# A change to a kernel

A Trainium2 kernel in Tile for eight cores. Each change is traced through the code before it is run; then its result is given, and at the end why.

## The reference

~~~python
import numpy as np
import jax
import jax.numpy as jnp
def _softmax(x, axis=-1):
    return jax.nn.softmax(x, axis=axis)
def _gelu(x):
    return jax.nn.gelu(x, approximate=True)
def _silu(x):
    return jax.nn.silu(x)
def _sigmoid(x):
    return jax.nn.sigmoid(x)
def _layernorm(x, axis=-1, eps=1e-05):
    m = jnp.mean(x, axis=axis, keepdims=True)
    v = jnp.var(x, axis=axis, keepdims=True)
    return (x - m) / jnp.sqrt(v + eps)
def _scatter_add(tgt, idx, src, axis=0):
    return tgt.at[idx].add(src)
def _segment_sum(src, seg, n):
    return jax.ops.segment_sum(src, seg, n)
kernel_name = 'mk_seq_preln_d1_jaxref_r4_9e9750'
def setup_float32(seed: int=0):
    np.random.seed(seed)
    _w = jnp.asarray
    def _L0_attn_setup():
        import jax, jax.numpy as jnp
        import numpy as np
        EPS = 1e-08
        def rms_norm_multihead(x, weight):
            x32 = x.astype(jnp.float32)
            normed = x32 * jax.lax.rsqrt(jnp.mean(x32 * x32, axis=-1, keepdims=True) + EPS)
            return normed.astype(x.dtype) * weight
        key = jax.random.key(0)
        k0, k1, k2 = jax.random.split(key, 3)
        B, L, D, H = (2, 256, 256, 16)
        d = D // H
        X = jax.random.normal(k0, (B, L, D), dtype=jnp.float32)
        Wq = jax.random.normal(k1, (D, D), dtype=jnp.float32) * 0.02
        Wv = jax.random.normal(k2, (D, D), dtype=jnp.float32) * 0.02
        q_norm_w = jnp.ones((H, d), dtype=jnp.float32)
        v_norm_w = jnp.ones((H, d), dtype=jnp.float32)
        return {'X': X, 'Wq': Wq, 'Wv': Wv, 'q_norm_w': q_norm_w, 'v_norm_w': v_norm_w}
    _L0_attn_in = _L0_attn_setup()
    def _L0_ffn_setup():
        import jax, jax.numpy as jnp
        import numpy as np
        TOP_K = 4
        CAP_FACTOR = 4
        def swiglu(x, w1, w2, w3):
            return jax.nn.silu(x @ w1) * (x @ w3) @ w2
        key = jax.random.key(0)
        ks = jax.random.split(key, 8)
        B, S, D, H, E = (2, 512, 256, 128, 32)
        Hs = 2 * H
        sd = lambda *sh: 1.0 / np.sqrt(sh[-2])
        x = jax.random.normal(ks[0], (B, S, D), dtype=jnp.float32)
        Wg = jax.random.normal(ks[1], (D, E), dtype=jnp.float32) * (1.0 / np.sqrt(D))
        W1 = jax.random.normal(ks[2], (E, D, H), dtype=jnp.float32) * (1.0 / np.sqrt(D))
        W3 = jax.random.normal(ks[3], (E, D, H), dtype=jnp.float32) * (1.0 / np.sqrt(D))
        W2 = jax.random.normal(ks[4], (E, H, D), dtype=jnp.float32) * (1.0 / np.sqrt(H))
        Ws1 = jax.random.normal(ks[5], (D, Hs), dtype=jnp.float32) * (1.0 / np.sqrt(D))
        Ws3 = jax.random.normal(ks[6], (D, Hs), dtype=jnp.float32) * (1.0 / np.sqrt(D))
        Ws2 = jax.random.normal(ks[7], (Hs, D), dtype=jnp.float32) * (1.0 / np.sqrt(Hs))
        return {'x': x, 'Wg': Wg, 'W1': W1, 'W2': W2, 'W3': W3, 'Ws1': Ws1, 'Ws2': Ws2, 'Ws3': Ws3}
    _L0_ffn_in = _L0_ffn_setup()
    _d = {'L0_attn_X': _L0_attn_in['X'], 'L0_attn_Wq': _L0_attn_in['Wq'], 'L0_attn_Wv': _L0_attn_in['Wv'], 'L0_attn_q_norm_w': _L0_attn_in['q_norm_w'], 'L0_attn_v_norm_w': _L0_attn_in['v_norm_w'], 'L0_ffn_Wg': _L0_ffn_in['Wg'], 'L0_ffn_W1': _L0_ffn_in['W1'], 'L0_ffn_W2': _L0_ffn_in['W2'], 'L0_ffn_W3': _L0_ffn_in['W3'], 'L0_ffn_Ws1': _L0_ffn_in['Ws1'], 'L0_ffn_Ws2': _L0_ffn_in['Ws2'], 'L0_ffn_Ws3': _L0_ffn_in['Ws3']}
    _x0 = _d['L0_attn_X']
    _d['L0_attn_X'] = jax.random.normal(jax.random.fold_in(jax.random.key(0), 1), (2, 2048, 256), dtype=_x0.dtype)
    del _x0
    return _d
def reference_float32(L0_attn_X, L0_attn_Wq, L0_attn_Wv, L0_attn_q_norm_w, L0_attn_v_norm_w, L0_ffn_Wg, L0_ffn_W1, L0_ffn_W2, L0_ffn_W3, L0_ffn_Ws1, L0_ffn_Ws2, L0_ffn_Ws3):
    def _L0_attn_ref(X, Wq, Wv, q_norm_w, v_norm_w):
        import jax, jax.numpy as jnp
        import numpy as np
        EPS = 1e-08
        def rms_norm_multihead(x, weight):
            x32 = x.astype(jnp.float32)
            normed = x32 * jax.lax.rsqrt(jnp.mean(x32 * x32, axis=-1, keepdims=True) + EPS)
            return normed.astype(x.dtype) * weight
        B, L, D = X.shape
        H, d = q_norm_w.shape
        K = X.reshape(B, L, H, d)
        Q = rms_norm_multihead((X @ Wq.T).reshape(B, L, H, d), q_norm_w)
        V = rms_norm_multihead((X @ Wv.T).reshape(B, L, H, d), v_norm_w)
        W = jnp.cumsum(jnp.einsum('blhd,blhe->blhde', K, V), axis=1)
        out = jnp.einsum('blhd,blhde->blhe', Q, W).reshape(B, L, D)
        return out
    def _L0_ffn_ref(x, Wg, W1, W2, W3, Ws1, Ws2, Ws3):
        import jax, jax.numpy as jnp
        import numpy as np
        TOP_K = 4
        CAP_FACTOR = 4
        def swiglu(x, w1, w2, w3):
            return jax.nn.silu(x @ w1) * (x @ w3) @ w2
        B, S, D = x.shape
        E = Wg.shape[1]
        T = B * S
        xf = x.reshape(T, D)
        scores = jax.nn.softmax(xf @ Wg, axis=-1)
        weights, indices = jax.lax.top_k(scores, TOP_K)
        P = T * TOP_K
        pair_expert = indices.reshape(-1)
        pair_token = jnp.repeat(jnp.arange(T), TOP_K)
        pair_weight = weights.reshape(-1).astype(xf.dtype)
        C = CAP_FACTOR * P // E
        y = jnp.zeros_like(xf)
        for e in range(E):
            pos = jnp.nonzero(pair_expert == e, size=C, fill_value=P)[0]
            valid = pos < P
            safe = jnp.minimum(pos, P - 1)
            tok = jnp.where(valid, pair_token[safe], 0)
            w = jnp.where(valid, pair_weight[safe], 0.0)
            xg = xf[tok]
            out = swiglu(xg, W1[e], W2[e], W3[e]) * w[:, None]
            y = y.at[tok].add(out)
        z = swiglu(xf, Ws1, Ws2, Ws3)
        return (y + z).reshape(B, S, D)
    x = L0_attn_X
    x = x + _L0_attn_ref(_layernorm(x, axis=-1), L0_attn_Wq, L0_attn_Wv, L0_attn_q_norm_w, L0_attn_v_norm_w)
    x = x + _L0_ffn_ref(_layernorm(x, axis=-1), L0_ffn_Wg, L0_ffn_W1, L0_ffn_W2, L0_ffn_W3, L0_ffn_Ws1, L0_ffn_Ws2, L0_ffn_Ws3)
    return x
_drawn_inputs = setup_float32
def setup_float32(seed=0):
    import zlib
    import numpy as np
    out = dict(_drawn_inputs(seed))
    spreads = {'L0_attn_q_norm_w': (1.0, 0.2), 'L0_attn_v_norm_w': (1.0, 0.2)}
    factors = {'L0_ffn_Wg': 8.0,
     'L0_ffn_W1': 8.0,
     'L0_ffn_W2': 8.0,
     'L0_ffn_W3': 8.0,
     'L0_ffn_Ws1': 8.0,
     'L0_ffn_Ws2': 8.0,
     'L0_ffn_Ws3': 8.0}
    for name, (base, spread) in spreads.items():
        noise = np.random.default_rng([zlib.crc32(name.encode()), seed]).standard_normal(out[name].shape)
        drawn = base * np.exp(spread * noise) if base else spread * noise
        out[name] = jnp.asarray(drawn.astype(out[name].dtype))
    for name, factor in factors.items():
        out[name] = (out[name] * factor).astype(out[name].dtype)
    return out
def setup_inputs():
    return {k: jnp.asarray(v).astype(jnp.bfloat16) for k, v in setup_float32(0).items()}
def reference(**inputs):
    out = reference_float32(**{k: v.astype(jnp.float32) for k, v in inputs.items()})
    return jax.tree.map(lambda v: v.astype(jnp.bfloat16), out)
~~~

## The kernel

This version passes the check below. Parts that the changes do not touch are left out, as marked.

~~~python
import contextlib
import numpy as np
import ml_dtypes
import concourse.bass as bass
import concourse.tile as tile
from concourse import mybir
from concourse.libnrt import PhysicalAddress, get_dma_mask_from_physical, logical_to_physical_core_id
F32 = mybir.dt.float32
BF = mybir.dt.bfloat16
ACTF = mybir.ActivationFunctionType
ALU = mybir.AluOpType
AX = mybir.AxisListType
GROUPS = [list(range(8))]
E = 32
CAP = 2048.0
CJ = 32
def input_shard_spec():
    return {"L0_attn_X": ("core_a", ("core_b", "hbm"), None)}
def _consts():
    p = np.arange(128)
    ident = np.eye(128)
    causal = (p[:, None] <= p[None, :]).astype(np.float64)
    strict = (p[:, None] < p[None, :]).astype(np.float64)
    bd = (p[:, None] // 16 == p[None, :] // 16).astype(np.float64)
    ones = np.ones((128, 128))
# ... lines 26 to 37 left out
def MASK(src, dst):
    return get_dma_mask_from_physical(src, dst)
def kernel(tc: tile.TileContext, ins: dict, outs: list) -> None:
# ... lines 41 to 47 left out
    PE, ACT, DVE, POOL, SP = (mybir.EngineType.PE, mybir.EngineType.Activation, mybir.EngineType.DVE,
                              mybir.EngineType.Pool, mybir.EngineType.SP)
    with contextlib.ExitStack() as st:
        big = st.enter_context(tc.sbuf_pool(name="big", bufs=1))
        wk = st.enter_context(tc.sbuf_pool(name="wk", bufs=3))
        ps = st.enter_context(tc.psum_pool(name="ps", bufs=4))
        wb = [ps.tile([128, 512], F32, name=f"w{i}", tag=f"w{i}", bufs=1) for i in range(4)]
        turn, held = [0], set()
        def hold():
            while turn[0] % 4 in held:
                turn[0] += 1
            held.add(turn[0] % 4)
            return turn[0] % 4
        def pw(shape, dt=F32):
            while turn[0] % 4 in held:
                turn[0] += 1
            b = wb[turn[0] % 4][:]
            turn[0] += 1
            if dt != F32:
                b = b.bitcast(dt)
            if len(shape) == 3:
                return b[:, :shape[1] * shape[2]].rearrange("p (a b) -> p a b", b=shape[2])
            if len(shape) == 4:
                return b.rearrange("p (a b c) -> p a b c", b=shape[2], c=shape[3])
            return b
        def pyt(shape, dt=F32):
            return ps.tile(shape, dt, name="y", tag="y", bufs=2)
        nc.scalar.preload_act_table_set("natural_log_exp_and_others")
        x = big.tile([128, 4, 256], BF, name="x")
# ... lines 77 to 79 left out
        ca = big.tile([128, ca_np.shape[1]], BF, name="ca")
        cb = big.tile([128, cb_np.shape[1]], BF, name="cb")
        wq = big.tile([128, 2, 256], BF, name="wq")
        wv = big.tile([128, 2, 256], BF, name="wv")
        qwc = big.tile([128, 2], BF, name="qwc")
        vwb = big.tile([128, 256], BF, name="vwb")
        cm = big.tile([128, 16], F32, name="cm")
        wg = big.tile([128, 2, E], BF, name="wg")
        ws1 = big.tile([128, 2, 256], BF, name="ws1")
        ws3 = big.tile([128, 2, 256], BF, name="ws3")
        ws2 = big.tile([128, 2, 256], BF, name="ws2")
# ... lines 91 to 97 left out
        NU = 4
        wall = big.tile([128, 3, E, 256], BF, name="wall")
        wts = [wall[:, :, 8 * u:8 * u + 8, :] for u in range(NU)]
        def load_weights(u, k):
            es = slice(8 * u, 8 * u + 8)
            if k < 2:
                nc.sync.dma_start(out=wts[u][:, k, :, :].rearrange("p e (c h) -> p e c h", c=2),
                                  in_=ins["L0_ffn_W" + "13"[k]][es, :, :].rearrange("e (p c) h -> p e c h", c=2))
            else:
                nc.sync.dma_start(out=wts[u][:, 2, :, :], in_=ins["L0_ffn_W2"][es, :, :].rearrange("e p d -> p e d"))
        wload = [(u, k) for u in range(NU) for k in range(3)]
        EARLY = 4
# ... lines 110 to 113 left out
        def load_rest():
            nc.sync.dma_start(out=wg[:], in_=ins["L0_ffn_Wg"][:, :].rearrange("(p c) e -> p c e", c=2))
            nc.sync.dma_start(out=ws1[:], in_=ins["L0_ffn_Ws1"][:, :].rearrange("(p c) h -> p c h", c=2))
            nc.sync.dma_start(out=ws3[:], in_=ins["L0_ffn_Ws3"][:, :].rearrange("(p c) h -> p c h", c=2))
            nc.sync.dma_start(out=ws2[:], in_=ins["L0_ffn_Ws2"][:, :].rearrange("(c p) d -> p c d", p=128))
            for (u, k) in wload[EARLY:]:
                load_weights(u, k)
# ... lines 121 to 127 left out
        ones = cb[:, 256:384]
        st.enter_context(tc.manual_schedule(engines={PE, ACT, DVE, POOL, SP}))
        every = big.tile([128, 8, 32], BF, name="every")
        coll1 = tc.collective(replica_groups=GROUPS, shared_outs=[every[:]], sems=1)
        cc1 = coll1.__enter__()
        zer = big.tile([128, 512], BF, name="zer")
        nc.vector.memset(zer[:], 0.0)
        eps = big.tile([128, 2], F32, name="eps")
# ... lines 136 to 140 left out
        iota = big.tile([128, 4, CJ, 8], BF, name="iota")
        nc.gpsimd.iota(iota[:], pattern=[[0, 4], [1, CJ], [0, 8]], base=1, channel_multiplier=0,
                       allow_small_or_imprecise_dtypes=True)
        vwq = big.tile([128, 2, 128], BF, name="vwq")
        qeo = big.tile([128, 2, 2], F32, name="qeo")
        cmI = big.tile([128, 8, 128], BF, name="cmI")
        nc.gpsimd.tensor_tensor(out=qeo[:, :, 0], in0=qwc[:], in1=even.to_broadcast([128, 2]), op=ALU.mult)
        nc.gpsimd.tensor_tensor(out=qeo[:, :, 1], in0=qwc[:], in1=odd.to_broadcast([128, 2]), op=ALU.mult)
        stats = big.tile([128, 2, 4, 6], F32, name="stats")
        mv = big.tile([128, 2, 4, 2], F32, name="mv")
        rs = big.tile([128, 2, 4], F32, name="rs")
        nb = big.tile([128, 2, 4], F32, name="nb")
        def ln_stats(i, src, t):
            nc.vector.bn_stats(out=stats[:, i, t, :], in_=src[:, t, :])
            nc.vector.bn_aggr(out=mv[:, i, t, :], in_=stats[:, i, t, :])
        def rsqrt(dst, src, e, scale=1.0):
            nc.scalar.activation(out=dst, in_=src, func=ACTF.Ln, bias=eps[:, e:e + 1], scale=scale)
            nc.scalar.activation(out=dst, in_=dst, func=ACTF.Exp, scale=-0.5)
        def ln_rstd(i, hf):
            hs = slice(2 * hf, 2 * hf + 2)
            rsqrt(rs[:, i, hs], mv[:, i, hs, 1], 0)
        def ln_apply(i, src, dst, t, eng):
            if eng == "v":
                nc.vector.tensor_scalar(out=dst[:, t, :], in0=src[:, t, :], scalar1=mv[:, i, t, 0:1],
                                        scalar2=rs[:, i, t:t + 1], op0=ALU.subtract, op1=ALU.mult)
            else:
                nc.vector.scalar_tensor_tensor(out=nb[:, i, t:t + 1], in0=mv[:, i, t, 0:1], scalar=-1.0,
                                               in1=rs[:, i, t:t + 1], op0=ALU.mult, op1=ALU.mult)
                nc.scalar.activation(out=dst[:, t, :], in_=src[:, t, :], func=ACTF.Identity,
                                     scale=rs[:, i, t:t + 1], bias=nb[:, i, t:t + 1])
        def cp(eng, out, in_):
            if eng == "v":
                return nc.vector.tensor_copy(out=out, in_=in_)
            return nc.scalar.copy(out=out, in_=in_)
        xn = big.tile([128, 4, 256], BF, name="xn")
        wvT = big.tile([128, 2, 256], BF, name="wvT")
        wvs = big.tile([128, 2, 256], BF, name="wvs")
        wqT = big.tile([128, 2, 256], BF, name="wqT")
        xnT = big.tile([128, 2, 512], BF, name="xnT")
        qT = big.tile([128, 2, 512], BF, name="qT")
        sqT = big.tile([128, 2, 512], BF, name="sqT")
        kT = [big.tile([128, 2, 512], BF, name=f"kT{i}") for i in range(2)]
        vn = big.tile([128, 4, 256], BF, name="vn")
        rv = big.tile([128, 2, 32], F32, name="rv")
        rmsq = big.tile([128, 4, 16], F32, name="rmsq")
        rq = big.tile([128, 4, 16], F32, name="rq")
        xr = big.tile([128, 4, 256], BF, name="xr")
        Lb = [None] + [big.tile([128, 2, 128], BF, name=f"Lb{t}") for t in range(1, 4)]
        Sbd = big.tile([128, 2, 128], BF, name="Sbd")
        mine = big.tile([128, 32], BF, name="mine")
        x1 = big.tile([128, 4, 256], F32, name="x1")
        xf = big.tile([128, 4, 256], BF, name="xf")
        xfT = big.tile([128, 2, 512], BF, name="xfT")
        def flip_weight(w, wT):
            pt = pw([128, 2, 256], BF)
            for c in range(2):
                for o in range(2):
                    nc.tensor.transpose(pt[:, c, o * 128:(o + 1) * 128], w[:, o, c * 128:(c + 1) * 128], ident)
            nc.scalar.copy(out=wT[:], in_=pt[:])
        def transposes(src, hf, strided):
            pt = pw([128, 2, 256], BF)
            for c in range(2):
                for tt in range(2):
                    t = 2 * hf + tt
                    sl = src[:, t, c::2] if strided else src[:, t, c * 128:(c + 1) * 128]
                    nc.tensor.transpose(pt[:, c, tt * 128:(tt + 1) * 128], sl, ident)
            return pt
        def projT(wT, hf, alloc):
            p = alloc([128, 2, 256])
            for c in range(2):
                for k in range(2):
                    nc.tensor.matmul(p[:, c, :], lhsT=wT[:, k, c * 128:(c + 1) * 128],
                                     rhs=xnT[:, k, hf * 256:(hf + 1) * 256], start=(k == 0), stop=(k == 1))
            return p
        def pot(shape, dt=F32):
            return ps.tile(shape, dt, name="o", tag="o", bufs=2)
# ... lines 217 to 241 left out
        for hf in range(2):
            p = projT(wvT, hf, pw)
            sq = wk.tile([128, 2, 256], BF, name="sq")
# ... lines 245 to 250 left out
        for hf in range(2):
# ... lines 252 to 265 left out
        for hf in range(2):
            nc.scalar.copy(out=qT[:, :, hf * 256:(hf + 1) * 256], in_=pq[hf][:])
        for hf in range(2):
# ... lines 269 to 272 left out
        def state(n, alloc):
            pS = alloc([128, 2, 128])
            for t in range(n):
                for c in range(2):
                    nc.tensor.matmul(pS[:, c, :], lhsT=xn[:, t, c * 128:(c + 1) * 128],
                                     rhs=vn[:, t, c * 128:(c + 1) * 128], start=(t == 0 and c == 0),
                                     stop=(t == n - 1), skip_group_check=True)
            return pS
        def square_q(i):
            sl = slice(i * 256, (i + 1) * 256)
            nc.vector.tensor_tensor(out=sqT[:, :, sl], in0=qT[:, :, sl], in1=qT[:, :, sl], op=ALU.mult)
        def query_scale_mm():
            for t in range(4):
                for c in range(2):
                    nc.tensor.matmul(psq[:, t, :], lhsT=sqT[:, c, t * 128:(t + 1) * 128], rhs=hsel[c],
                                     start=(c == 0), stop=(c == 1), skip_group_check=True)
        ats, pas = {}, {}
        KEEP_WARM = ()
        def scores(k):
            score_mm(k)
            raw_mask(k)
        def fill(n):
            pf = pw([128, 512])
            for _ in range(n):
                nc.tensor.matmul(pf[:], lhsT=zer[:, 0:128], rhs=zer[:], start=True, stop=True)
        def score_mm(k):
            tp, kk = divmod(k, 8)
            c, g = divmod(kk, 4)
            pa = pw([128, 4, 128])
            if k in KEEP_WARM:
                nc.tensor.matmul(pa[:], lhsT=zer[:, 0:128], rhs=zer[:], start=True, stop=True, skip_group_check=True)
            for j in range(4):
                t, par = tp * 2 + j // 2, j % 2
                nc.tensor.matmul(pa[:, j, :],
                                 lhsT=kT[par][g * 32:(g + 1) * 32, c, t * 128:(t + 1) * 128],
                                 rhs=qT[g * 32:(g + 1) * 32, c, t * 128:(t + 1) * 128],
                                 start=True, stop=True, skip_group_check=True)
            pas[k] = pa
        def dve_mask(k):
            at = ats[k] = wk.tile([128, 4, 128], BF, name="at", bufs=14)
            nc.vector.tensor_tensor(out=at[:], in0=pas[k][:], in1=causal.unsqueeze(1).to_broadcast([128, 4, 128]),
                                    op=ALU.mult)
        def raw_mask(k):
            at = ats[k] = wk.tile([128, 4, 128], BF, name="at", bufs=14)
            raw = wk.tile([128, 4, 128], BF, name="raw", bufs=6)
            nc.scalar.copy(out=raw[:], in_=pas[k][:])
            nc.gpsimd.affine_select(out=at[:], in_=raw[:], pattern=[[0, 4], [1, 128]], base=0,
                                    channel_multiplier=-1, compare_op=ALU.is_ge, fill=0.0)
        def intra(k):
            tp, kk = divmod(k, 8)
            c, g = divmod(kk, 4)
            for j in range(4):
                t, h = tp * 2 + j // 2, c * 8 + g * 2 + j % 2
                nc.tensor.matmul(po[t][:, h * 16:(h + 1) * 16], lhsT=ats[k][:, j, :],
                                 rhs=vn[:, t, h * 16:(h + 1) * 16], start=False, stop=False, skip_group_check=True)
        def inter(t, S):
            for c in range(2):
                nc.tensor.matmul(po[t][:, c * 128:(c + 1) * 128], lhsT=qT[:, c, t * 128:(t + 1) * 128],
                                 rhs=S[:, c, :], start=False, stop=False, skip_group_check=True)
        def local_state(n):
            pS = state(n, pyt)
            nc.vector.tensor_tensor(out=Lb[n][:], in0=pS[:], in1=vwq[:], op=ALU.mult)
        po2 = [pot([128, 2, 256]) for _ in range(2)]
        po = [po2[t // 2][:, t % 2, :] for t in range(4)]
        def clear(i, n=1):
            for _ in range(n):
                nc.tensor.matmul(po2[i][:], lhsT=zer[:, 0:128], rhs=zer[:], start=True, stop=False,
                                 skip_group_check=True)
        psq = pyt([128, 4, 16])
        square_q(0)
        scores(0)
# ... lines 344 to 346 left out
        scores(2)
        pS = state(4, pyt)
        clear(0)
        scores(3)
        score_mm(4)
        query_scale_mm()
        tot = wk.tile([128, 2, 128], F32, name="tot", bufs=1)
        nc.vector.tensor_tensor(out=tot[:], in0=pS[:], in1=vwq[:], op=ALU.mult)
        with nc.allow_low_precision(reason="one nonzero term per sum"):
            nc.vector.tensor_reduce(out=mine[:].rearrange("p (c d) -> p c d", c=2),
                                    in_=tot[:].rearrange("p c (h d) -> p c d h", d=16), axis=AX.X, op=ALU.add)
        inc = cc1.remote_dma_broadcast_einops(every[:], mine[:], remote_sem=cc1.sems[0], repeat="R p f -> S p R f")
        cc1.wait_inc(cc1.sems[0], inc, acquire=[every[:]])
        coll1.__exit__(None, None, None)
        nc.sync.dma_start(out=wts[1][0:1, 1, 0, 0:1], in_=every[0:1, 0, 0:1])
        load_rest()
        def residual(i, eng):
            ts_ = slice(2 * i, 2 * i + 2)
            eng.tensor_tensor(out=xr[:, ts_, :].rearrange("p t (h d) -> p (t h) d", d=16),
                                    in0=x[:, ts_, :].rearrange("p t (h d) -> p (t h) d", d=16),
                                    in1=rmsq[:, ts_, :].rearrange("p t h -> p (t h)").unsqueeze(2)
                                    .to_broadcast([128, 32, 16]), op=ALU.mult)
        def add_residual(i):
            nc.tensor.matmul(po2[i][:], lhsT=ident, rhs=xr[:, 2 * i:2 * i + 2, :], start=False, stop=False,
                             skip_group_check=True)
        def query_scale():
            nc.scalar.activation(out=rq[:], in_=psq[:], func=ACTF.Ln, bias=eps[:, 1:2], scale=1.0 / 16)
            nc.scalar.activation(out=rmsq[:], in_=rq[:], func=ACTF.Exp, scale=0.5)
            nc.scalar.activation(out=rq[:], in_=rq[:], func=ACTF.Exp, scale=-0.5)
        def incoming():
            psin = pyt([128, 32])
            for r in range(8):
                nc.tensor.matmul(psin[:], lhsT=cmI[:, r, :], rhs=every[:, r, :], start=(r == 0), stop=(r == 7))
            nc.vector.tensor_tensor(
                out=Sbd[:].rearrange("p c (h d) -> p c h d", d=16),
                in0=bd.rearrange("p (h d) -> p h d", d=16).unsqueeze(1).to_broadcast([128, 2, 8, 16]),
                in1=psin[:].rearrange("p (c d) -> p c d", c=2).unsqueeze(2).to_broadcast([128, 2, 8, 16]),
                op=ALU.mult)
        query_scale()
        dve_mask(4)
        clear(0)
        scores(5)
        scores(6)
        clear(1)
        residual(0, nc.vector)
        local_state(1)
# ... lines 393 to 397 left out
        dve_mask(7)
        clear(1)
        add_residual(0)
        inter(1, Lb[1])
        inter(0, Sbd)
        inter(1, Sbd)
        for k in (5, 6, 7):
            intra(k)
# ... lines 406 to 408 left out
        def settle(ts_):
            for t in ts_:
                nc.vector.tensor_tensor(out=x1[:, t, :].rearrange("p (h d) -> p h d", d=16),
                                        in0=po[t].rearrange("p (h d) -> p h d", d=16),
                                        in1=rq[:, t, :].unsqueeze(2).to_broadcast([128, 16, 16]), op=ALU.mult)
        def settle_stats(ts_):
            for t in ts_:
                nc.vector.bn_stats(out=stats[:, 1, t, :], in_=x1[:, t, :])
            for t in ts_:
                nc.vector.bn_aggr(out=mv[:, 1, t, :], in_=stats[:, 1, t, :])
        wgp = big.tile([128, 2, 4, 8], BF, name="wgp")
        top = big.tile([128, 4, 8], F32, name="top")
        msk = big.tile([128, 4, E], BF, name="msk")
        rm = big.tile([128, 4, E], BF, name="rm")
        G = [big.tile([128, 4, CJ, 8], BF, name=f"G{t}") for t in range(4)]
        xg = [big.tile([128, 2, 2, 4, CJ, 8], BF, name=f"xg{h}") for h in range(2)]
        nmax = big.tile([128, 4], F32, name="nmax")
        sume = big.tile([128, 4], F32, name="sume")
        ex = big.tile([128, 4, E], F32, name="ex")
        hsh = [big.tile([128, 2, 256], BF, name=f"hsh{k}") for k in range(2)]
        plr = [None, None]
        def exps(hf):
            for t in (2 * hf, 2 * hf + 1):
                nc.scalar.activation(out=ex[:, t, :], in_=plr[hf][:, t % 2, :], func=ACTF.Exp,
                                     bias=nmax[:, t:t + 1], accum_out=sume[:, t:t + 1])
        def choose_logits(hf):
            ts_ = (2 * hf, 2 * hf + 1)
            hs = slice(2 * hf, 2 * hf + 2)
            plr[hf] = pyt([128, 2, E])
            lgt = plr[hf]
            for t in ts_:
                for c in range(2):
                    nc.tensor.matmul(lgt[:, t % 2, :], lhsT=xfT[:, c, t * 128:(t + 1) * 128],
                                     rhs=wgp[:, c, :, :].rearrange("p i g -> p (i g)"),
                                     start=(c == 0), stop=(c == 1), skip_group_check=True)
            for t in ts_:
                nc.vector.max(out=top[:, t, :], in_=lgt[:, t % 2, :])
            nc.vector.tensor_scalar(out=nmax[:, hs], in0=top[:, hs, 0], scalar1=-1.0, scalar2=None, op0=ALU.mult)
            exps(hf)
            nc.vector.tensor_tensor(out=msk[:, hs, :], in0=lgt[:], in1=top[:, hs, 3:4].to_broadcast([128, 2, E]),
                                    op=ALU.is_ge)
        def choose_rank(hf):
            hs = slice(2 * hf, 2 * hf + 2)
            prk = pyt([128, 2, E])
            nc.tensor.matmul(prk[:], lhsT=strict, rhs=msk[:, hs, :], start=True, stop=True, skip_group_check=True)
            nc.vector.scalar_tensor_tensor(out=rm[:, hs, :], in0=prk[:], scalar=1.0, in1=msk[:, hs, :],
                                           op0=ALU.add, op1=ALU.mult)
        def onehot(t, eng):
            eng.tensor_tensor(
                out=G[t][:], in0=rm[:, t, :].rearrange("p (i g) -> p i g", g=8).unsqueeze(2)
                .to_broadcast([128, 4, CJ, 8]), in1=iota[:], op=ALU.is_equal)
        gps = {}
        def gather_mm(t, ns=range(4)):
            for n in ns:
                c, k = divmod(n, 2)
                gps[t, n] = pw([128, 512])
                nc.tensor.matmul(gps[t, n][:], lhsT=xf[:, t, c::2],
                                 rhs=G[t][:, 2 * k:2 * k + 2, :, :].rearrange("p i j g -> p (i j g)"),
                                 start=True, stop=True, skip_group_check=True)
        def gather_out(t, n, eng):
            c, k = divmod(n, 2)
            cp(eng, xg[t // 2][:, c, t % 2, 2 * k:2 * k + 2, :, :].rearrange("p i j g -> p (i j g)"), gps[t, n][:])
        def gather(t, engs):
            for n in range(4):
                gather_mm(t, (n,))
                gather_out(t, n, engs[n])
        def shared_in(hf, pg, pu):
            sl = slice(hf * 256, (hf + 1) * 256)
            for (p_, w_) in ((pg, ws1), (pu, ws3)):
                for k in range(2):
                    for c in range(2):
                        nc.tensor.matmul(p_[:, k, :], lhsT=w_[:, c, k * 128:(k + 1) * 128], rhs=xfT[:, c, sl],
                                         start=(c == 0), stop=(c == 1), skip_group_check=True)
            return pg, pu
        def shared_act(hf, pg, pu):
            s = wk.tile([128, 2, 256], BF, name="s")
            nc.scalar.activation(out=s[:], in_=pg[:], func=ACTF.Silu)
            nc.vector.tensor_tensor(out=hsh[hf][:], in0=s[:], in1=pu[:], op=ALU.mult)
        def shared_out(hf):
            for t in (2 * hf, 2 * hf + 1):
                for k in range(2):
                    nc.tensor.matmul(po[t], lhsT=hsh[hf][:, k, (t % 2) * 128:(t % 2 + 1) * 128], rhs=ws2[:, k, :],
                                     start=False, stop=False, skip_group_check=True)
        nc.gpsimd.tensor_copy(out=wgp[:].rearrange("p c i g -> p c g i"),
                              in_=wg[:].rearrange("p c (g i) -> p c g i", i=4))
# ... lines 494 to 497 left out
        dve_mask(12)
        clear(1, 2)
        ln_rstd(1, 0)
        scores(13)
        ln_apply(1, x1, xf, 1, "a")
        score_mm(14)
        score_mm(15)
        raw_mask(15)
        local_state(2)
        add_residual(1)
        ln_apply(1, x1, xf, 0, "v")
        dve_mask(14)
        clear(0, 2)
        pt0 = transposes(xf, 0, True)
        cp("v", xfT[:, 0, 0:256], pt0[:, 0, :])
        cp("a", xfT[:, 1, 0:256], pt0[:, 1, :])
        local_state(3)
        for k in (8, 9, 10):
            intra(k)
        choose_logits(0)
        inter(2, Sbd)
        inter(3, Sbd)
        inter(2, Lb[2])
        inter(3, Lb[3])
        choose_rank(0)
        onehot(0, nc.vector)
        for k in range(11, 16):
            intra(k)
        settle((2, 3))
        settle_stats((2, 3))
        kept = hold()
        sh0 = shared_in(0, po2[0], wb[kept][:].rearrange("p (a b) -> p a b", b=256))
        gather_mm(0, (0, 1, 2))
        gather_out(0, 0, "a")
        gather_out(0, 1, "a")
        ln_rstd(1, 1)
        gather_mm(0, (3,))
        onehot(1, nc.vector)
        gather_out(0, 2, "a")
        ln_apply(1, x1, xf, 2, "v")
        ln_apply(1, x1, xf, 3, "v")
        gather_out(0, 3, "a")
        clear(1)
        gather_mm(1, (0,))
        gather_out(1, 0, "v")
        pt1 = transposes(xf, 1, True)
        cp("a", xfT[:, 0, 256:512], pt1[:, 0, :])
        cp("v", xfT[:, 1, 256:512], pt1[:, 1, :])
        gather_mm(1, (1, 2))
        gather_out(1, 1, "a")
        choose_logits(1)
        choose_rank(1)
        gather_mm(1, (3,))
        gather_out(1, 2, "v")
        gather_out(1, 3, "v")
        held.discard(kept)
        shared_act(0, *sh0)
        clear(1)
        cnt = big.tile([128, E], F32, name="cnt")
        cntall = big.tile([128, 8, E], F32, name="cntall")
        wf = big.tile([128, 4, E], F32, name="wf")
        wfb = big.tile([128, 4, E], BF, name="wfb")
        onehot(2, nc.vector)
        onehot(3, nc.vector)
        pc = pyt([128, 4, E])
        nc.tensor.matmul(pc[:], lhsT=ones, rhs=msk[:], start=True, stop=True, skip_group_check=True)
        cts = big.tile([128, 4, E], F32, name="cts")
        nc.vector.tensor_copy(out=cts[:], in_=pc[:])
        nc.vector.tensor_reduce(out=cnt[:], in_=cts[:].rearrange("p t e -> p e t"), axis=AX.X, op=ALU.add)
        nc.vector.reciprocal(out=sume[:], in_=sume[:])
        with tc.collective(replica_groups=GROUPS, shared_outs=[cntall[:]], sems=1) as cc:
            inc = cc.remote_dma_broadcast_einops(cntall[:], cnt[:], remote_sem=cc.sems[0], repeat="R p f -> S p R f")
            cc.wait_inc(cc.sems[0], inc, acquire=[cntall[:]])
        base = big.tile([128, 5, E], F32, name="base")
        most = big.tile([128, 2], F32, name="most")
        over = big.tile([128, 1], mybir.dt.int32, name="over")
        nc.vector.tensor_reduce(out=most[:, 0:1], in_=cts[:].rearrange("p t e -> p (t e)"), axis=AX.X, op=ALU.max)
        nc.vector.tensor_scalar(out=over[:], in0=most[:, 0:1], scalar1=float(CJ), scalar2=None, op0=ALU.is_gt)
        wo = big.tile([128, 4, E], F32, name="wo")
        so = big.tile([128, 512], BF, name="so")
        ho = big.tile([128, 512], BF, name="ho")
        def spill():
            pg, pu, py = pw([128, 512]), pw([128, 512]), pyt([128, 2, 256])
            for t in range(4):
                nc.vector.scalar_tensor_tensor(
                    out=wo[:, t, :].rearrange("p (g i) -> p i g", i=4), in0=rm[:, t, :].rearrange("p (i g) -> p i g", g=8),
                    scalar=float(CJ), in1=wfb[:, t, :].rearrange("p (i g) -> p i g", g=8), op0=ALU.is_gt, op1=ALU.mult)
            with tc.For_i(0, E) as e:
                for (p_, k) in ((pg, 0), (pu, 1)):
                    for c in range(2):
                        nc.tensor.matmul(p_[:], lhsT=wall[:, k, bass.ds(e, 1), c * 128:(c + 1) * 128],
                                         rhs=xfT[:, c, :], start=(c == 0), stop=(c == 1))
                nc.scalar.activation(out=so[:], in_=pg[:], func=ACTF.Silu)
                nc.vector.tensor_tensor(out=ho[:], in0=so[:], in1=pu[:], op=ALU.mult)
                for t in range(4):
                    nc.tensor.matmul(py[:, t % 2, :], lhsT=ho[:, t * 128:(t + 1) * 128], rhs=wall[:, 2, bass.ds(e, 1), :],
                                     start=True, stop=True, skip_group_check=True)
                    nc.vector.scalar_tensor_tensor(out=x1[:, t, :], in0=py[:, t % 2, :],
                                                   scalar=wo[:, t, bass.ds(e, 1)], in1=x1[:, t, :],
                                                   op0=ALU.mult, op1=ALU.add)
        def capacity():
            nc.gpsimd.tensor_tensor(out=ex[:], in0=ex[:], in1=msk[:], op=ALU.mult)
            nc.gpsimd.tensor_tensor(out=wf[:], in0=ex[:], in1=sume[:].unsqueeze(2).to_broadcast([128, 4, E]),
                                    op=ALU.mult)
            tmp2 = wk.tile([128, 8, E], F32, name="tmp2", bufs=1)
            nc.vector.tensor_tensor(out=tmp2[:], in0=cntall[:],
                                    in1=cm[:, 8:16].unsqueeze(2).to_broadcast([128, 8, E]), op=ALU.mult)
            nc.vector.tensor_reduce(out=base[:, 0, :], in_=tmp2[:].rearrange("p r f -> p f r"), axis=AX.X, op=ALU.add)
            for t in range(3):
                nc.gpsimd.tensor_tensor(out=base[:, t + 1, :], in0=base[:, t, :], in1=cts[:, t, :], op=ALU.add)
            nc.gpsimd.tensor_tensor(out=base[:, 0:4, :], in0=base[:, 0:4, :], in1=rm[:], op=ALU.add)
            nc.vector.scalar_tensor_tensor(out=wfb[:], in0=base[:, 0:4, :], scalar=CAP, in1=wf[:], op0=ALU.is_le,
                                           op1=ALU.mult)
        Gw = [big.tile([128, 4, CJ, 8], BF, name=f"Gw{t}") for t in range(4)]
        GwT = big.tile([128, 4, 8, 128], BF, name="GwT")
        ysb = [big.tile([128, NU, 2, 2, 256], BF, name=f"ysb{h}") for h in range(2)]
        def weigh(t):
            nc.gpsimd.tensor_tensor(
                out=Gw[t][:], in0=G[t][:], in1=wfb[:, t, :].rearrange("p (i g) -> p i g", g=8).unsqueeze(2)
                .to_broadcast([128, 4, CJ, 8]), op=ALU.mult)
        def flip(t):
            pt = pw([128, 8, 128], BF)
            gw = Gw[t][:].rearrange("p i j g -> p (i j g)")
            for g in range(8):
                nc.tensor.transpose(pt[:, g, :], gw[:, g::8], ident)
            cp("v" if t % 2 else "a", GwT[:, t, :, :], pt[:])
        def ffn_in(hf, u):
            pg, pu = pw([128, 2, 4, 64]), pw([128, 2, 4, 64])
            for (p_, k) in ((pg, 0), (pu, 1)):
                for gg in range(2):
                    for i in range(4):
                        for c in range(2):
                            nc.tensor.matmul(p_[:, gg, i, :],
                                             lhsT=wall[:, k, 8 * u + 4 * gg + i, c * 128:(c + 1) * 128],
                                             rhs=xg[hf][:, c, :, i, :, 2 * u + gg],
                                             start=(c == 0), stop=(c == 1), skip_group_check=True)
            s = wk.tile([128, 2, 4, 64], BF, name="s")
            nc.scalar.activation(out=s[:], in_=pg[:], func=ACTF.Silu)
            hh = wk.tile([128, 2, 4, 64], BF, name="hh")
            nc.vector.tensor_tensor(out=hh[:], in0=s[:], in1=pu[:], op=ALU.mult)
            return hh
        def ffn_out(hf, u, hh):
            for gg in range(2):
                py = pyt([128, 2, 256])
                for tt in range(2):
                    for i in range(4):
                        nc.tensor.matmul(py[32 * i:32 * i + 32, tt, :], lhsT=hh[:, gg, i, tt * 32:(tt + 1) * 32],
                                         rhs=wts[u][:, 2, 4 * gg + i, :], start=True, stop=True, skip_group_check=True)
                cp("v" if gg and u % 2 else "a", ysb[hf][:, u, gg, :, :], py[:])
        o = [big.tile([128, 256], BF, name=f"o{t}") for t in range(4)]
        allo = [big.tile([128, 8, 256], BF, name=f"allo{t}") for t in range(4)]
        rows = out_rows.rearrange("(r t p) d -> t p r d", t=4, p=128)
        phys = [[logical_to_physical_core_id(lg, n4, trn_type="TRN2") for lg in range(128)] for n4 in range(2)]
        n_arms = 128 if phys[0] == phys[1] else 512
        def scatter(t):
            hf, tt = t // 2, t % 2
            for u in range(NU):
                for gg in range(2):
                    nc.tensor.matmul(po[t], lhsT=GwT[:, t, 2 * u + gg, :], rhs=ysb[hf][:, u, gg, tt, :], start=False,
                                     stop=(u == NU - 1 and gg == 1), skip_group_check=True)
            nc.vector.tensor_tensor(out=o[t][:], in0=po[t], in1=x1[:, t, :], op=ALU.add)
        def ship(ts_):
            with tc.collective(replica_groups=GROUPS, shared_outs=[allo[t][:] for t in ts_], sems=len(ts_)) as cc:
                for arm in tc.SwitchCoreId([POOL, SP], n=n_arms):
                    lgc = arm.logical % 128
                    me = lgc % 8
# ... lines 664 to 667 left out
                                      routing_id=dst.rid, dma_engine_mask=MASK(ph[lgc], ph[lgc - me]))
                    if me == 0:
                        for k, t in enumerate(ts_):
                            n = sum(bin(MASK(ph[lgc + r], ph[lgc])).count("1") for r in range(8))
                            cc.wait_inc(cc.sems[k], n, acquire=[allo[t][:]])
                            nc.sync.dma_start(out=rows[t], in_=allo[t][:])
        hh = ffn_in(0, 0)
        clear(0)
        gather_mm(2)
        gather_out(2, 0, "v")
        gather_out(2, 1, "v")
        shared_out(0)
        gather_out(2, 2, "v")
        gather_out(2, 3, "a")
        h2 = ffn_in(0, 1)
        ffn_out(0, 0, hh)
        hh = h2
        sh = shared_in(1, pw([128, 2, 256]), pw([128, 2, 256]))
        shared_act(1, *sh)
        capacity()
        flag = nc.values_load(over[0:1, 0:1], engines=[PE, ACT, DVE, POOL, SP], min_val=0, max_val=1)
        for t in range(4):
            weigh(t)
        h2 = ffn_in(0, 2)
        ffn_out(0, 1, hh)
        hh = h2
        gather(3, "avav")
        shared_out(1)
        h2 = ffn_in(0, 3)
        ffn_out(0, 2, hh)
        hh = h2
        h2 = ffn_in(1, 0)
        ffn_out(0, NU - 1, hh)
        hh = h2
        flip(0)
        h2 = ffn_in(1, 1)
        flip(1)
        ffn_out(1, 0, hh)
        hh = h2
        with tc.If(flag > 0):
            spill()
        scatter(0)
        h2 = ffn_in(1, 2)
        scatter(1)
        ffn_out(1, 1, hh)
        hh = h2
        flip(2)
        h2 = ffn_in(1, 3)
        flip(3)
        ffn_out(1, 2, hh)
        ffn_out(1, 3, h2)
        scatter(2)
        scatter(3)
        ship((0, 1, 2, 3))
~~~

## The check

Each version is built for the chip and then run in the instruction-level simulator with its race detector on. The run must end, and the outputs must be finite and agree with the reference within bounds. A version can fail by a data race, a semaphore race, a deadlock, NaN or inf, wrong values, a read of memory that it has not written, or a refusal by the build. The simulator fills memory that was never written with NaN and refuses most reads of bytes that still belong to an earlier tile. Tile gives a tile its slot at its first write; tiles of one tag take their slots in the order in which the code first writes them, while other ready work may be reordered; a deadlock over slots is found when the kernel is built.

## Change 1, to the kernel above

~~~diff
--- before.py
+++ after.py
@@ -427,10 +427,6 @@
         ex = big.tile([128, 4, E], F32, name="ex")
         hsh = [big.tile([128, 2, 256], BF, name=f"hsh{k}") for k in range(2)]
         plr = [None, None]
-        def exps(hf):
-            for t in (2 * hf, 2 * hf + 1):
-                nc.scalar.activation(out=ex[:, t, :], in_=plr[hf][:, t % 2, :], func=ACTF.Exp,
-                                     bias=nmax[:, t:t + 1], accum_out=sume[:, t:t + 1])
         def choose_logits(hf):
             ts_ = (2 * hf, 2 * hf + 1)
             hs = slice(2 * hf, 2 * hf + 2)
@@ -444,7 +440,6 @@
             for t in ts_:
                 nc.vector.max(out=top[:, t, :], in_=lgt[:, t % 2, :])
             nc.vector.tensor_scalar(out=nmax[:, hs], in0=top[:, hs, 0], scalar1=-1.0, scalar2=None, op0=ALU.mult)
-            exps(hf)
             nc.vector.tensor_tensor(out=msk[:, hs, :], in0=lgt[:], in1=top[:, hs, 3:4].to_broadcast([128, 2, E]),
                                     op=ALU.is_ge)
         def choose_rank(hf):
@@ -457,6 +452,36 @@
             eng.tensor_tensor(
                 out=G[t][:], in0=rm[:, t, :].rearrange("p (i g) -> p i g", g=8).unsqueeze(2)
                 .to_broadcast([128, 4, CJ, 8]), in1=iota[:], op=ALU.is_equal)
+        def exps(hf):
+            for t in (2 * hf, 2 * hf + 1):
+                nc.scalar.activation(out=ex[:, t, :], in_=plr[hf][:, t % 2, :], func=ACTF.Exp,
+                                     bias=nmax[:, t:t + 1], accum_out=sume[:, t:t + 1])
+        ysb = [big.tile([128, NU, 2, 2, 256], BF, name=f"ysb{h}") for h in range(2)]
+        def ffn_in(hf, u, before=None):
+            pg, pu = pw([128, 2, 4, 64]), pw([128, 2, 4, 64])
+            for (p_, k) in ((pg, 0), (pu, 1)):
+                for gg in range(2):
+                    for i in range(4):
+                        for c in range(2):
+                            nc.tensor.matmul(p_[:, gg, i, :],
+                                             lhsT=wall[:, k, 8 * u + 4 * gg + i, c * 128:(c + 1) * 128],
+                                             rhs=xg[hf][:, c, :, i, :, 2 * u + gg],
+                                             start=(c == 0), stop=(c == 1), skip_group_check=True)
+            if before:
+                shared_act(0, *before)
+            s = wk.tile([128, 2, 4, 64], BF, name="s")
+            nc.scalar.activation(out=s[:], in_=pg[:], func=ACTF.Silu)
+            hh = wk.tile([128, 2, 4, 64], BF, name="hh")
+            nc.vector.tensor_tensor(out=hh[:], in0=s[:], in1=pu[:], op=ALU.mult)
+            return hh
+        def ffn_out(hf, u, hh):
+            for gg in range(2):
+                py = pyt([128, 2, 256])
+                for tt in range(2):
+                    for i in range(4):
+                        nc.tensor.matmul(py[32 * i:32 * i + 32, tt, :], lhsT=hh[:, gg, i, tt * 32:(tt + 1) * 32],
+                                         rhs=wts[u][:, 2, 4 * gg + i, :], start=True, stop=True, skip_group_check=True)
+                cp("v" if gg and u % 2 else "a", ysb[hf][:, u, gg, :, :], py[:])
         gps = {}
         def gather_mm(t, ns=range(4)):
             for n in ns:
@@ -515,18 +540,19 @@
         for k in (8, 9, 10):
             intra(k)
         choose_logits(0)
+        exps(0)
         inter(2, Sbd)
         inter(3, Sbd)
         inter(2, Lb[2])
-        inter(3, Lb[3])
         choose_rank(0)
         onehot(0, nc.vector)
+        inter(3, Lb[3])
         for k in range(11, 16):
             intra(k)
         settle((2, 3))
         settle_stats((2, 3))
         kept = hold()
-        sh0 = shared_in(0, po2[0], wb[kept][:].rearrange("p (a b) -> p a b", b=256))
+        sh = shared_in(0, po2[0], wb[kept][:].rearrange("p (a b) -> p a b", b=256))
         gather_mm(0, (0, 1, 2))
         gather_out(0, 0, "a")
         gather_out(0, 1, "a")
@@ -534,37 +560,45 @@
         gather_mm(0, (3,))
         onehot(1, nc.vector)
         gather_out(0, 2, "a")
+        ln_apply(1, x1, xf, 3, "a")
         ln_apply(1, x1, xf, 2, "v")
-        ln_apply(1, x1, xf, 3, "v")
-        gather_out(0, 3, "a")
+        gather_out(0, 3, "v")
         clear(1)
         gather_mm(1, (0,))
-        gather_out(1, 0, "v")
+        gather_out(1, 0, "a")
         pt1 = transposes(xf, 1, True)
         cp("a", xfT[:, 0, 256:512], pt1[:, 0, :])
         cp("v", xfT[:, 1, 256:512], pt1[:, 1, :])
         gather_mm(1, (1, 2))
         gather_out(1, 1, "a")
         choose_logits(1)
+        gather_out(1, 2, "a")
+        exps(1)
+        gather_mm(1, (3,))
         choose_rank(1)
-        gather_mm(1, (3,))
-        gather_out(1, 2, "v")
         gather_out(1, 3, "v")
         held.discard(kept)
-        shared_act(0, *sh0)
+        onehot(2, nc.vector)
         clear(1)
+        hh = ffn_in(0, 0, sh)
+        gather_mm(2, (0,))
+        gather_out(2, 0, "v")
+        clear(0)
+        gather_mm(2, (1,))
+        gather_out(2, 1, "v")
         cnt = big.tile([128, E], F32, name="cnt")
         cntall = big.tile([128, 8, E], F32, name="cntall")
         wf = big.tile([128, 4, E], F32, name="wf")
         wfb = big.tile([128, 4, E], BF, name="wfb")
-        onehot(2, nc.vector)
+        cts = big.tile([128, 4, E], F32, name="cts")
+        def count():
+            pc = pyt([128, 4, E])
+            nc.tensor.matmul(pc[:], lhsT=ones, rhs=msk[:], start=True, stop=True, skip_group_check=True)
+            nc.vector.tensor_copy(out=cts[:], in_=pc[:])
+            nc.vector.tensor_reduce(out=cnt[:], in_=cts[:].rearrange("p t e -> p e t"), axis=AX.X, op=ALU.add)
+            nc.vector.reciprocal(out=sume[:], in_=sume[:])
         onehot(3, nc.vector)
-        pc = pyt([128, 4, E])
-        nc.tensor.matmul(pc[:], lhsT=ones, rhs=msk[:], start=True, stop=True, skip_group_check=True)
-        cts = big.tile([128, 4, E], F32, name="cts")
-        nc.vector.tensor_copy(out=cts[:], in_=pc[:])
-        nc.vector.tensor_reduce(out=cnt[:], in_=cts[:].rearrange("p t e -> p e t"), axis=AX.X, op=ALU.add)
-        nc.vector.reciprocal(out=sume[:], in_=sume[:])
+        count()
         with tc.collective(replica_groups=GROUPS, shared_outs=[cntall[:]], sems=1) as cc:
             inc = cc.remote_dma_broadcast_einops(cntall[:], cnt[:], remote_sem=cc.sems[0], repeat="R p f -> S p R f")
             cc.wait_inc(cc.sems[0], inc, acquire=[cntall[:]])
@@ -606,11 +640,11 @@
             for t in range(3):
                 nc.gpsimd.tensor_tensor(out=base[:, t + 1, :], in0=base[:, t, :], in1=cts[:, t, :], op=ALU.add)
             nc.gpsimd.tensor_tensor(out=base[:, 0:4, :], in0=base[:, 0:4, :], in1=rm[:], op=ALU.add)
+        def admit():
             nc.vector.scalar_tensor_tensor(out=wfb[:], in0=base[:, 0:4, :], scalar=CAP, in1=wf[:], op0=ALU.is_le,
                                            op1=ALU.mult)
         Gw = [big.tile([128, 4, CJ, 8], BF, name=f"Gw{t}") for t in range(4)]
         GwT = big.tile([128, 4, 8, 128], BF, name="GwT")
-        ysb = [big.tile([128, NU, 2, 2, 256], BF, name=f"ysb{h}") for h in range(2)]
         def weigh(t):
             nc.gpsimd.tensor_tensor(
                 out=Gw[t][:], in0=G[t][:], in1=wfb[:, t, :].rearrange("p (i g) -> p i g", g=8).unsqueeze(2)
@@ -621,29 +655,6 @@
             for g in range(8):
                 nc.tensor.transpose(pt[:, g, :], gw[:, g::8], ident)
             cp("v" if t % 2 else "a", GwT[:, t, :, :], pt[:])
-        def ffn_in(hf, u):
-            pg, pu = pw([128, 2, 4, 64]), pw([128, 2, 4, 64])
-            for (p_, k) in ((pg, 0), (pu, 1)):
-                for gg in range(2):
-                    for i in range(4):
-                        for c in range(2):
-                            nc.tensor.matmul(p_[:, gg, i, :],
-                                             lhsT=wall[:, k, 8 * u + 4 * gg + i, c * 128:(c + 1) * 128],
-                                             rhs=xg[hf][:, c, :, i, :, 2 * u + gg],
-                                             start=(c == 0), stop=(c == 1), skip_group_check=True)
-            s = wk.tile([128, 2, 4, 64], BF, name="s")
-            nc.scalar.activation(out=s[:], in_=pg[:], func=ACTF.Silu)
-            hh = wk.tile([128, 2, 4, 64], BF, name="hh")
-            nc.vector.tensor_tensor(out=hh[:], in0=s[:], in1=pu[:], op=ALU.mult)
-            return hh
-        def ffn_out(hf, u, hh):
-            for gg in range(2):
-                py = pyt([128, 2, 256])
-                for tt in range(2):
-                    for i in range(4):
-                        nc.tensor.matmul(py[32 * i:32 * i + 32, tt, :], lhsT=hh[:, gg, i, tt * 32:(tt + 1) * 32],
-                                         rhs=wts[u][:, 2, 4 * gg + i, :], start=True, stop=True, skip_group_check=True)
-                cp("v" if gg and u % 2 else "a", ysb[hf][:, u, gg, :, :], py[:])
         o = [big.tile([128, 256], BF, name=f"o{t}") for t in range(4)]
         allo = [big.tile([128, 8, 256], BF, name=f"allo{t}") for t in range(4)]
         rows = out_rows.rearrange("(r t p) d -> t p r d", t=4, p=128)
@@ -671,32 +682,34 @@
                             n = sum(bin(MASK(ph[lgc + r], ph[lgc])).count("1") for r in range(8))
                             cc.wait_inc(cc.sems[k], n, acquire=[allo[t][:]])
                             nc.sync.dma_start(out=rows[t], in_=allo[t][:])
-        hh = ffn_in(0, 0)
-        clear(0)
-        gather_mm(2)
-        gather_out(2, 0, "v")
-        gather_out(2, 1, "v")
-        shared_out(0)
+        h2 = ffn_in(0, 1)
+        gather_mm(2, (2,))
         gather_out(2, 2, "v")
-        gather_out(2, 3, "a")
-        h2 = ffn_in(0, 1)
         ffn_out(0, 0, hh)
         hh = h2
+        gather_mm(2, (3,))
+        gather_out(2, 3, "v")
+        shared_out(0)
         sh = shared_in(1, pw([128, 2, 256]), pw([128, 2, 256]))
         shared_act(1, *sh)
-        capacity()
-        flag = nc.values_load(over[0:1, 0:1], engines=[PE, ACT, DVE, POOL, SP], min_val=0, max_val=1)
-        for t in range(4):
-            weigh(t)
         h2 = ffn_in(0, 2)
         ffn_out(0, 1, hh)
         hh = h2
-        gather(3, "avav")
+        gather_mm(3)
+        gather_out(3, 0, "a")
+        gather_out(3, 1, "v")
+        gather_out(3, 2, "a")
+        gather_out(3, 3, "v")
         shared_out(1)
         h2 = ffn_in(0, 3)
         ffn_out(0, 2, hh)
         hh = h2
+        capacity()
         h2 = ffn_in(1, 0)
+        admit()
+        flag = nc.values_load(over[0:1, 0:1], engines=[PE, ACT, DVE, POOL, SP], min_val=0, max_val=1)
+        for t in range(4):
+            weigh(t)
         ffn_out(0, NU - 1, hh)
         hh = h2
         flip(0)
~~~

### Trace

1. The hunks, in the diff's order.
 - `exps` moves out of `choose_logits`. It touches `plr[hf]` (PSUM tag "y", 2 slots), `nmax`, `ex` and `sume`.
 - `ysb`, `ffn_in` and `ffn_out` move up. `ffn_in` gains `before`, calling `shared_act(0, *before)` after its matmuls (two `pw` banks, tags "s" and "hh").
 - `exps(0)` follows `choose_logits(0)`, and `inter(3, Lb[3])` goes after `onehot(0)`.
 - `sh0` becomes `sh`: `po2[0]` and `wb[kept]`.
 - Engines change for `gather_out(0, 3)`, `gather_out(1, 0)`, `gather_out(1, 2)` and `ln_apply` of t=3.
 - `exps(1)` follows `gather_out(1, 2)`. `onehot(2)`, `ffn_in(0, 0, sh)`, parts of `gather_mm(2)` and `clear(0)` move ahead of the counts.
 - The counts become `count()`, `capacity` is split and gains `admit`, and the tail is reordered.

2. Names and first writes. `ffn_in` names `shared_act`, defined further down, but its first call comes after that definition. `wall`, `xg`, `wts`, `NU` and `cp` exist before the first call. `cts` is allocated before `count()` runs, and `count()` runs before the reads of `cts` in `most` and `capacity`. `wfb` is now written by `admit()`, which precedes every `weigh(t)` and `spill()`. `base` and `wf` come from `capacity()`, which precedes `admit()`. Every name has its writer first.

3. Do the moved `exps` calls still find their PSUM tile? Tag "y" has two slots. `exps(0)` comes before `choose_rank(0)` allocates `prk`. `exps(1)` comes after `choose_logits(1)` and before `choose_rank(1)`. No third "y" tile is first written in between, so the in-order engines have no slot cycle here. `sume` is complete before the reciprocal in `count()`. `nmax` is written by VectorE before either call.

4. Operands on new engines. `cp("a", ...)` is a ScalarE copy from PSUM to bf16 SBUF, and `ln_apply` with "a" writes `nb[:, 1, 3:4]` on VectorE before ScalarE reads it. The Trainium skill's PSUM page lets ScalarE and VectorE read PSUM and bars GpSimd. The GpSimd work (`weigh`, `capacity`) takes only SBUF operands. Legal.

5. The bank ring, from `kept = hold()`. Let h be `turn[0] % 4` at that point. `hold` adds h to `held` and does not advance `turn`. `sh` then holds gate = `po2[0]` and up = `wb[h]`. While h is held, each `pw` skips it:
 - `gather_mm(0, (0, 1, 2))`: h+1, h+2, h+3.
 - `gather_mm(0, (3,))`: h+1, after `gather_out(0, 0)`.
 - `gather_mm(1, (0,))`: h+2, after `gather_out(0, 1)`.
 - `transposes(xf, 1, True)`: h+3, after `gather_out(0, 2)`.
 - `gather_mm(1, (1, 2))`: h+1 and h+2, after `gather_out(0, 3)` and `gather_out(1, 0)`.
 - `gather_mm(1, (3,))`: h+3, after both copies of `pt1`.
 That is nine calls, three trips over three banks. Every gather result is read in code before its bank is handed out again.

6. Where does `turn` stand after the ninth call? The first call finds h, skips to h+1 and leaves h+2. The third uses h+3 and leaves h+4. The ninth uses h+11 and leaves h+12, which is h modulo 4. `choose_logits`, `choose_rank`, `onehot` and `clear` do not call `pw`.

7. Next comes `held.discard(kept)`, then `onehot(2)` and `clear(1)`, then `hh = ffn_in(0, 0, sh)`. Its first line is `pg, pu = pw([128, 2, 4, 64]), pw([128, 2, 4, 64])`. With nothing held and `turn` at h, `pg` is `wb[h]` and `pu` is `wb[h+1]`. So `pg` is the very bank that holds the shared up projection.

8. Is that bank read before the overwrite? In the old code `shared_act(0, *sh0)` stood right after `held.discard(kept)`, ahead of any `pw`. In the new code the sequence inside `ffn_in` is 32 matmuls into `p_ = pg`, 32 into `pu`, then `if before: shared_act(0, *before)`. The `pg` matmuls go over gg 0..1, i 0..3, c 0..1. First trip: gg=0, i=0, columns 0..63. Middle: gg=1, i=0, columns 256..319. Last: gg=1, i=3, columns 448..511. Each c=0 matmul has `start=True`, so it overwrites. All 512 fp32 columns of bank h, on all 128 partitions, then hold the first eight experts' W1 products.

9. What does `shared_act` read? `nc.scalar.activation(out=s[:], in_=pg[:], func=ACTF.Silu)` takes its gate from `po2[0]`, intact until the later `clear(0)`. `nc.vector.tensor_tensor(out=hsh[0][:], in0=s[:], in1=pu[:])` takes `wb[h]`. Code order puts that read after the expert matmuls, and it is the same tile, so the tracked dependency makes VectorE wait for them. It reads finite, written, wrong data: expert gate products in place of `xfT @ ws3`.

10. Could this surface first as a race or a refused read? All accesses are through the one never-reallocated tile `wb[h]`, and they are ordered by that dependency. The bytes were written and belong to no other tile. Nothing is unordered, so this is a matter of values only.

11. How far does it carry? `shared_out(0)` multiplies `hsh[0]` by `ws2` into `po[0]` and `po[1]`. `scatter(0)` and `scatter(1)` add these to the output, so 256 of each core's 512 tokens carry a wrong shared-expert term. The FFN weights are scaled by 8, so that term is large.

12. The rest of the tail, with `turn` at h+2. `gather_mm(2, (0,))` takes h+2, `gather_mm(2, (1,))` h+3, `ffn_in(0, 1)` h and h+1, `gather_mm(2, (2,))` h+2, `gather_mm(2, (3,))` h+3, `shared_in(1)` h and h+1, `ffn_in(0, 2)` h+2 and h+3, `gather_mm(3)` all four. Each has its reader issued before reuse. `clear(0)` follows the read of `po2[0]` and precedes `shared_out(0)`. The "y" tiles of `ffn_out` are read at once by `cp`. The inside of `ship` is partly left out, and its call does not change.

13. Weighing. One fault is certain on every schedule: bank h is reassigned to the expert gate before the shared up projection is consumed. Nothing found earlier stops the build or the run, and the values remain finite. The forecast is a complete run whose output differs from the reference far beyond rounding.

Verdict before the run: it gives wrong values (chance of passing: 3 in 100).

### Result

The version gave wrong values.

~~~text
AssertionError: relative error 5.296534e-01 > 2e-2
assert 0.5296534359732391 < 0.02
~~~

## Trying a fix

Steps 7 to 9 found this fault: `held.discard(kept)` frees `wb[h]` before `ffn_in(0, 0, sh)` draws its banks. The finite relative error 0.5297 against 2e-2 fits that overwritten operand. The hold must last until `shared_act` inside that call has been issued.

~~~diff
--- before.py
+++ after.py
@@ -578,8 +578,8 @@
         choose_rank(1)
         gather_out(1, 3, "v")
-        held.discard(kept)
         onehot(2, nc.vector)
         clear(1)
         hh = ffn_in(0, 0, sh)
+        held.discard(kept)
         gather_mm(2, (0,))
         gather_out(2, 0, "v")
~~~

With h held, `ffn_in` takes h+1 and h+2, whose last contents `gather_out(1, 1, "a")` and `gather_out(1, 2, "a")` have read. `wb[h]` stays intact for `shared_act`. Later draws shift by one: `gather_mm(2, (0,))` takes h+3 after `gather_out(1, 3, "v")`, and `gather_mm(2, (1,))` takes h after the shared product. The remaining calls, `spill` included, also find consumed banks. No space is added. A second, hidden fault in the reordered tail is the main risk. Chance of passing: 92 in 100.

The patched version passed the check.

The pass bears out the early discard as what the check met. The patch cures the fault, moving one line and giving up no part of the change; the patched version was not run on a chip. "The hold must last" is too strong: one more `turn[0] += 1` before `ffn_in(0, 0, sh)` would also steer its draws past h. Calling `shared_act` ahead of the `pw` line in `ffn_in` is another place to mend.

## Why change 1 failed

The rule is in the code: `pw` avoids a bank only while its number is in `held`, and Tile keeps program order on one tile, so it faithfully orders the overwrite before the read. The original kernel ran `shared_act(0, *sh0)` before the next `pw`.

A chip would be harmed too: the same instructions overwrite the same data in the same order.

The trace in hindsight. The forecast was right, by the real cause. Steps 6 to 8 decided it, and the pass of the patched version bears them out. Step 8 is false in one count: "32 matmuls into `p_ = pg`, 32 into `pu`". The loops give 2 · 4 · 2 = 16 into each, 32 in all; its column ranges are right and the overwrite stands. Step 1's list of changed engines leaves out `gather_out(2, 3)`, which moves from ScalarE to VectorE. Step 1 also lists `onehot(2)` among the calls that move ahead of the counts, but it already stood ahead of them; it moves ahead of `clear(1)`. Nothing turns on either. The result settles step 10: the values were wrong, and no race or refused read was reported first.

To carry over. When a consumer is moved past a later allocation from a hand-rolled bank ring, step the ring's counter by hand and check that no draw that will be written lands on the consumer's bank before its last read has been issued; a hold kept until then is one way to ensure it. Dependency tracking orders such an overwrite and does not prevent it.
